# A change to a kernel

A Trainium2 kernel in raw Bass. Each change is traced through the code before it is run; then its result is given, and at the end why.

## The inputs

From the reference program:

~~~python
kernel_name = 'mk_decoder_postln_d2_seqx_r8_a44d4e'
~~~

The reference program's inputs, by name, type and shape:

~~~text
x: float32 [32, 128, 128]
ctx_1024: float32 [32, 128, 128]
mask_BxS2_bk0: bool [32, 128]
mask_Bx1xSxS2_ik1: int32 [32, 1, 128, 128]
L0_attn_Wk: float32 [128, 128]
L0_attn_Wv: float32 [128, 128]
L0_attn_Wr: float32 [128, 128]
L0_attn_Wo: float32 [128, 128]
L0_attn_spatial_decay: float32 [128]
L0_attn_spatial_first: float32 [128]
L0_attn_mix_k: float32 [128]
L0_attn_mix_v: float32 [128]
L0_attn_mix_r: float32 [128]
L0_xattn_sa_wq: float32 [128, 1024]
L0_xattn_sa_wk: float32 [128, 1024]
L0_xattn_sa_wv: float32 [128, 1024]
L0_xattn_sa_wo: float32 [1024, 128]
L0_xattn_sa_bo: float32 [128]
L0_xattn_ca_wq: float32 [128, 1024]
L0_xattn_ca_wk: float32 [128, 1024]
L0_xattn_ca_wv: float32 [128, 1024]
L0_xattn_ca_wo: float32 [1024, 128]
L0_xattn_ca_bo: float32 [128]
L0_xattn_ln1_g: float32 [128]
L0_xattn_ln1_b: float32 [128]
L0_xattn_ln2_g: float32 [128]
L0_xattn_ln2_b: float32 [128]
L0_xattn_ln3_g: float32 [128]
L0_xattn_ln3_b: float32 [128]
L0_xattn_fc1_w: float32 [128, 512]
L0_xattn_fc1_b: float32 [512]
L0_xattn_fc2_w: float32 [512, 128]
L0_xattn_fc2_b: float32 [128]
L0_ffn_norm_weight: float32 [128]
L0_ffn_gate_w: float32 [8, 128]
L0_ffn_w1: float32 [8, 256, 128]
L0_ffn_b1: float32 [8, 256]
L0_ffn_w2: float32 [8, 128, 256]
L0_ffn_b2: float32 [8, 128]
L1_attn_Wq: float32 [128, 128]
L1_attn_bq: float32 [128]
L1_attn_Wk: float32 [128, 128]
L1_attn_bk: float32 [128]
L1_attn_Wv: float32 [128, 128]
L1_attn_bv: float32 [128]
L1_attn_Wo: float32 [128, 128]
L1_attn_bo: float32 [128]
L1_xattn_Wq: float32 [128, 128]
L1_xattn_bq: float32 [128]
L1_xattn_Wk: float32 [128, 128]
L1_xattn_bk: float32 [128]
L1_xattn_Wv: float32 [128, 128]
L1_xattn_bv: float32 [128]
L1_xattn_Wo: float32 [128, 128]
L1_ffn_gate_w: float32 [8, 128]
L1_ffn_w1: float32 [8, 128, 448]
L1_ffn_w2: float32 [8, 448, 128]
L1_ffn_w3: float32 [8, 128, 448]
~~~

## The kernel

This version passes the check below. Parts that the changes do not touch are left out, as marked.

~~~python
from contextlib import ExitStack
import concourse.bass as bass
from concourse import mybir
F32 = mybir.dt.float32
BF16 = mybir.dt.bfloat16
ALU = mybir.AluOpType
ACT = mybir.ActivationFunctionType
AX = mybir.AxisListType
B, T, D = 32, 128, 128
NB = 4
NIT = B // NB
W = NB * T
BANK = 512
HEADS = 16
GH = 4
NG = NB * HEADS // GH
GB = HEADS // GH
INNER, DH0 = 1024, 64
DH1 = D // HEADS
# ... lines 20 to 33 left out
def done(n, per, k):
    value = n * per + (PRIME + k)
    return max(value, 1) if type(n) is int else value
def build(nc, ins, out):
    ctx = ExitStack()
    with ctx:
        def sb(name, shape, dt=F32):
            return ctx.enter_context(nc.sbuf_tensor(name, shape, dt))
        def sem(name):
            return ctx.enter_context(nc.semaphore(name))
        bank = [ctx.enter_context(nc.psum_tensor(f"bank{i}", [128, BANK], F32)) for i in range(8)]
        X = sb("X", [128, B, D])
        C = sb("C", [128, B, D])
        H = sb("H", [128, B, D])
        X4 = X[:].rearrange("p (i b) d -> p i (b d)", b=NB)
        C4 = C[:].rearrange("p (i b) d -> p i (b d)", b=NB)
        H4 = H[:].rearrange("p (i b) d -> p i (b d)", b=NB)
        ident = sb("ident", [128, 128])
        upper = sb("upper", [128, 128], BF16)
        headmask = sb("headmask", [128, HEADS])
        cosr = sb("cosr", [128, DH1])
        sinr = sb("sinr", [128, DH1])
        slot = sb("slot", [128, CAP])
        rank = sb("rank", [128, 8])
        half = sb("half", [128, NB])
        lneps = sb("lneps", [128, NB])
# ... lines 60 to 63 left out
        rows = {}
# ... lines 65 to 74 left out
        w_l1 = wsmall[:, 4 * D:8 * D]
# ... lines 76 to 89 left out
        res = sb("res", [128, NB, D])
        nrm = sb("nrm", [128, NB, D])
        xb = sb("xb", [128, W])
        xs = sb("xs", [128, W])
        cs = sb("cs", [128, W])
        stats = sb("stats", [128, NB1, 6])
        mv = sb("mv", [128, NB1, 2])
        var = sb("var", [128, NB1])
        rstd = sb("rstd", [128, NB1])
# ... lines 99 to 102 left out
        class Room:
            def __init__(self):
                self.at = 0
# ... lines 106 to 116 left out
        loaded = {k: sem("loaded_" + k) for k in ("consts", "x", "rwkv", "mix", "ctx", "small", "attention", "ff", "mask", "rows",
                                                  "moe1_w13", "moe1_w2")}
        setup_done = sem("setup_done")
        stage_end = sem("stage_end")
        stored = sem("stored")
        primed = {"pe": [], "act": [], "dve": [], "pool": [], "sp": []}
        def signal(name, producer):
            primed[producer].append(sem(name))
            return primed[producer][-1]
        class rk:
            fetched = signal("rk_fetched", "pool")
            xT_ready = signal("rk_xT_ready", "pe")
            xT_sb = signal("rk_xT_sb", "act")
            shift_sb = signal("rk_shift_sb", "act")
            kvr_ready = signal("rk_kvr_ready", "pe")
            exps = signal("rk_exps", "act")
# ... lines 133 to 135 left out
            res_sum = signal("rk_res_sum", "dve")
            stats = signal("rk_stats", "dve")
            rstd = signal("rk_rstd", "pool")
            normed = signal("rk_normed", "dve")
        class at:
            xT_ready = sem("at_xT_ready")
            xT_sb = sem("at_xT_sb")
            qk_ready = sem("at_qk_ready")
            qk_sb = sem("at_qk_sb")
            v_ready = sem("at_v_ready")
            v_sb = sem("at_v_sb")
            scores = sem("at_scores")
            maxes = sem("at_maxes")
            probs = sem("at_probs")
            scaled = sem("at_scaled")
            probsT = sem("at_probsT")
            probsT_sb = sem("at_probsT_sb")
            pv = sem("at_pv")
            heads_sb = sem("at_heads_sb")
            out_ready = sem("at_out_ready")
            xb_sb = sem("at_xb_sb")
            res_sum = sem("at_res_sum")
            stats = sem("at_stats")
            rstd = sem("at_rstd")
            normed = sem("at_normed")
            gained = sem("at_gained")
            affine = sem("at_affine")
        class ff:
            fetched = signal("ff_fetched", "pool")
            xT_ready = signal("ff_xT_ready", "pe")
            xT_sb = signal("ff_xT_sb", "act")
# ... lines 167 to 169 left out
            res_sum = signal("ff_res_sum", "dve")
            xb_sb = signal("ff_xb_sb", "pool")
            stats = signal("ff_stats", "dve")
            rstd = signal("ff_rstd", "pool")
            normed = signal("ff_normed", "dve")
            affine = signal("ff_affine", "pool")
        class g0:
            stats = signal("g0_stats", "dve")
            rstd = signal("g0_rstd", "pool")
            tokens = signal("g0_tokens", "dve")
# ... lines 180 to 183 left out
            gap = signal("g0_gap", "dve")
            gap_exp = signal("g0_gap_exp", "act")
            combine = signal("g0_combine", "dve")
        class m0:
            xT_ready = signal("m0_xT_ready", "pe")
            xT_sb = signal("m0_xT_sb", "act")
            bias = signal("m0_bias", "pe")
            up = signal("m0_up", "pe")
            gelu = signal("m0_gelu", "act")
            down = signal("m0_down", "pe")
            acc = signal("m0_acc", "dve")
            stats = signal("m0_stats", "dve")
# ... lines 196 to 219 stand in the diff
            mask_in_odd = signal("lx_mask_in_odd", "sp")
            mask_f = signal("lx_mask_f", "dve")
            proj_ready = signal("lx_proj_ready", "pe")
            proj_used = signal("lx_proj_used", "act")
            qblk = signal("lx_qblk", "pool")
            scores = signal("lx_scores", "pe")
            silu = signal("lx_silu", "act")
            masked = signal("lx_masked", "dve")
            pv = signal("lx_pv", "pe")
            heads_sb = signal("lx_heads_sb", "act")
            out_ready = signal("lx_out_ready", "pe")
            out_used = signal("lx_out_used", "dve")
            stats = signal("lx_stats", "dve")
            rstd = signal("lx_rstd", "pool")
            normed = signal("lx_normed", "dve")
        class g1:
            fetched = signal("g1_fetched", "pool")
            xT_ready = signal("g1_xT_ready", "pe")
            xT_sb = signal("g1_xT_sb", "act")
# ... lines 239 to 241 left out
            exps = signal("g1_exps", "act")
# ... lines 243 to 245 left out
        class m1:
# ... lines 247 to 260 left out
            res_sum = signal("m1_res_sum", "dve")
            stats = signal("m1_stats", "dve")
            rstd = signal("m1_rstd", "pool")
            normed = signal("m1_normed", "dve")
        def prime(eng, who):
            for s in primed[who]:
                eng.sem_inc(s, PRIME)
        def carry_wait(eng):
            if eng.engine == nc.gpsimd.engine:
                nc.gpsimd.tensor_tensor(carry[:, 0:1], carry[:, 1:2], carry[:, 1:2], ALU.add)
            else:
                nc.scalar.activation(carry[:, 2:3], carry[:, 1:2], ACT.Copy)
        def end_stage(eng, n):
            eng.drain().then_inc(stage_end, 1)
            eng.wait_ge(stage_end, 4 * (n + 1))
        def norm_stats(dve, stage, src, n):
            for b in range(n):
                nc.vector.bn_stats(stats[:, b, :], src[:, b, :])
            dve.drain()
            for b in range(n):
                last = nc.vector.bn_aggr(mv[:, b, :], stats[:, b, :])
            last.then_inc(stage.stats, 1)
        def fetch(pool, stage, pairs_, read, count):
            pool.drain()
            pool.wait_ge(read, count)
            carry_wait(pool)
            for dst, src in pairs_:
                last = nc.gpsimd.tensor_copy(dst[:, :], src)
            last.then_inc(stage.fetched, 1)
        def fetching(pool, fetch_, body, base=0):
# ... lines 291 to 295 left out
        def inv_std(pool, stage, n, eps, source):
            nc.gpsimd.tensor_tensor(var[:, 0:n], source, eps, ALU.add)
            pool.drain()
            nc.gpsimd.tensor_tensor(rstd[:, 0:n], var[:, 0:n], half[:, 0:1].to_broadcast([128, n]), ALU.pow)\
                .then_inc(stage.rstd, 1)
        def normalize(dve, stage, dst, src, n):
            for b in range(n):
                last = nc.vector.tensor_scalar(dst[:, b, :], src[:, b, :], mv[:, b, 0:1], rstd[:, b:b + 1],
                                               ALU.subtract, ALU.mult)
            last.then_inc(stage.normed, 1)
        def row4(name):
            return rows[name][:, :].unsqueeze(1).to_broadcast([128, NB, D])
        def by4(ap):
            return ap.rearrange("p (b d) -> p b d", b=NB)
# ... lines 310 to 410 left out
            def body(n):
                pool.wait_ge(rk.stats, done(n, 1, 1))
                inv_std(pool, rk, NB, lneps[:, 0:NB], mv[:, 0:NB, 1])
            fetching(pool, lambda n: fetch(pool, rk, [(xs, X4[:, n, :])], rk.xT_ready, done(n, 1, 0)), body)
        def steps():
            for n in range(-1, NG + 3):
                ot = (n - GB - 1) // GB if (n - GB - 1) % GB == 0 and n > GB else None
                wo = (n - GB - 2) // GB if (n - GB - 2) % GB == 0 and n > GB + 1 else None
                yield (n, n + 1 if n + 1 < NG else None, n if 0 <= n < NG else None,
                       n - 1 if 1 <= n <= NG else None, ot, wo)
# ... lines 421 to 426 left out
        S_BANK, PT_BANK, O_BANK, W_BANK = 0, 2, 4, 6
        def softmax_pe(pe, stage, n, scores, vaug, probs, probsT_sb, heads, headsT, wo, dh, wring, hook=None):
# ... lines 429 to 466 left out
            def __init__(self, pe, stage, per, first):
                self.pe, self.stage, self.per, self.first, self.count = pe, stage, per, first, 0
            def __call__(self, n):
                if self.count < 2:
                    self.first(n, self.count)
                else:
                    self.pe.wait_ge(self.stage.out_used, done(n, self.per, self.count - 1))
                self.count += 1
                return bank[W_BANK + (self.count - 1) % 2]
        def softmax_act(act, stage, n, nmax, probs, probsT_sb, hook=None):
            def exps(g):
                act.wait_ge(stage.maxes, done(n, NG, g + 1))
                act.wait_ge(stage.probsT, done(n, NG, g - 1))
                for h in range(GH):
                    last = nc.scalar.activation(probs[g % 2][:, h, :], bank[S_BANK + g % 2][:, h * T:(h + 1) * T],
                                                ACT.Exp, bias=nmax[:, g % 4, h:h + 1])
                last.then_inc(stage.probs, 1)
# ... lines 484 to 493 left out
        def softmax_dve(dve, stage, n, nmax, recip, heads, headsT, dh, out_per, xb_, hook=None):
# ... lines 495 to 551 left out
        UNITS = 2 * B
        def need(eng, s, count):
            if count > 0:
                eng.wait_ge(s, count)
# ... lines 556 to 562 left out
            def values(u):
                need(pe, at.xT_sb, u + 1)
                return w_att[unit(u)[0]], at_xT[u % 2][:, 0, :], at_xT[u % 2][:, unit(u)[0], :]
# ... lines 566 to 578 left out
            def turn(step, place, u, g):
                need(pe, at.scaled, 4 * u + g + 1)
                o = ring(step, place)
                for h in range(GH):
                    last = nc.tensor.transpose(o[:, h * T:(h + 1) * T], at_probs[:, g, h, :], ident[:])
                last.then_inc(at.probsT, 1)
# ... lines 585 to 619 left out
            def output(step, place, u):
                wo = w_att[unit(u)[0]][3]
                need(pe, at.heads_sb, 2 * u + 2)
                for t in range(NT0):
                    last = nc.tensor.matmul(ring(step, place)[:, 0:D], at_headsT[:, t, :], wo[:, t * D:(t + 1) * D],
                                            start=(t == 0), stop=(t == NT0 - 1))
                last.then_inc(at.out_ready, 1)
# ... lines 627 to 678 left out
            def exps(u, g):
                act.wait_ge(at.maxes, 4 * u + g + 1)
                need(act, at.probsT, 4 * u - 4 + g + 1)
                for h in range(GH):
                    last = nc.scalar.activation(at_probs[:, g, h, :], bank[g][:, h * T:(h + 1) * T], ACT.Exp,
                                                bias=at_nmax[:, g, h:h + 1], accum_out=at_den[:, g, h:h + 1])
                last.then_inc(at.probs, 1)
            def project(step, place, u, piece):
                act.wait_ge(at.qk_ready, 4 * u + piece + 1)
                dst = (at_q, at_k)[piece // 2][u % 2][:, 4 * (piece % 2):4 * (piece % 2) + 4, :]
                nc.scalar.activation(dst.rearrange("p t n -> p (t n)"), ring(step, place)[:, :], ACT.Copy,
                                     scale=DH0 ** -0.5 if piece < 2 else 1.0).then_inc(at.qk_sb, 1)
            def turned(step, place, u, g):
                act.wait_ge(at.probsT, 4 * u + g + 1)
                need(act, at.pv, 2 * u)
                nc.scalar.activation(at_probsT[:, g, :, :].rearrange("p h t -> p (h t)"), ring(step, place)[:, :],
                                     ACT.Copy).then_inc(at.probsT_sb, 1)
# ... lines 696 to 724 left out
            def heads(step, place, u, half):
                dve.wait_ge(at.pv, 2 * u + half + 1)
                need(dve, at.out_ready, u)
                nc.vector.tensor_copy(at_headsT[:, 4 * half:4 * half + 4, :].rearrange("p t n -> p (t n)"),
                                      ring(step, place)[:, :]).then_inc(at.heads_sb, 1)
            def greatest(u, g):
                dve.wait_ge(at.scores, 2 * u + g // 2 + 1)
                nc.vector.tensor_reduce(at_nmax[:, g, :], bank[g][:, :].rearrange("p (h t) -> p h t", h=GH),
                                        AX.X, ALU.max, negate=True).then_inc(at.maxes, 1)
# ... lines 734 to 777 left out
            def biased(u):
                a, b = unit(u)
                need(pool, at.res_sum, u - 1)
                if a == 1:
                    pool.wait_ge(at.affine, b + 1)
                nc.gpsimd.tensor_tensor(at_xb[u % 2], (X, H)[a][:, b, :], rows[("sa_bo", "ca_bo")[a]][:, :], ALU.add)\
                    .then_inc(at.xb_sb, 1)
# ... lines 785 to 958 left out
        def router0_act(act):
            L4 = g0_logits.rearrange("p (i b) e -> p i (b e)", b=NB)
            with act.Fori(0, NIT) as n:
# ... lines 962 to 968 left out
                nc.scalar.activation(L4[:, n, :], bank[1][:, 0:NB * E0], ACT.Copy).then_inc(g0.logits_sb, 1)
            act.wait_ge(g0.gap, PRIME + 1)
            nc.scalar.activation(g0_gap, g0_gap, ACT.Exp).then_inc(g0.gap_exp, 1)
# ... lines 972 to 978 left out
        def moe0_pe(pe):
            with pe.Fori(0, NIT) as n:
                pe.wait_ge(m0.xT_sb, done(n, 2, 1))
# ... lines 982 to 985 left out
                pe.wait_ge(m0.xT_sb, done(n, 2, 2))
# ... lines 987 to 989 left out
                last.then_inc(m0.bias, 1)
# ... lines 991 to 1009 left out
        def moe0_act(act):
            c4 = combine0.rearrange("p (i b) e -> p i (b e)", b=NB)
            with act.Fori(0, NIT) as n:
                act.drain()
                act.wait_ge(m0.down, done(n, E0, 0))
                carry_wait(act)
                act.drain()
                act.wait_ge(m0.acc, done(n, E0 + 1, 0))
                carry_wait(act)
                nc.scalar.activation(m0_tT[:, :], H4[:, n, :], ACT.Copy)
                nc.scalar.activation(m0_c.rearrange("p b e -> p (b e)"), c4[:, n, :], ACT.Copy)\
                    .then_inc(m0.xT_sb, 1)
                act.wait_ge(m0.xT_ready, done(n, 1, 1))
                nc.scalar.activation(m0_cT[:, :], bank[6][0:E0, :], ACT.Copy).then_inc(m0.xT_sb, 1)
                for k in range(E0 * NH0):
# ... lines 1025 to 1028 left out
                    nc.scalar.activation(m0_h[e % 2][:, t, :], bank[k % 4][:, :], ACT.Gelu,
                                         bias=cols["b1"][:, k:k + 1]).then_inc(m0.gelu, 1)
        def moe0_dve(dve):
            with dve.Fori(0, NIT) as n:
                dve.wait_ge(m0.bias, done(n, 1, 1))
                nc.vector.scalar_tensor_tensor(res[:].rearrange("p b d -> p (b d)"), X4[:, n, :], 2.0,
                                               bank[7][:, :], ALU.mult, ALU.add).then_inc(m0.acc, 1)
                dve.drain()
                for e in range(E0):
                    dve.wait_ge(m0.down, done(n, E0, e + 1))
                    for b in range(NB):
                        last = nc.vector.scalar_tensor_tensor(res[:, b, :], bank[4 + e % 2][:, b * D:(b + 1) * D],
                                                              m0_c[:, b, e:e + 1], res[:, b, :], ALU.mult, ALU.add)
                    last.then_inc(m0.acc, 1)
                    dve.drain()
                norm_stats(dve, m0, res, NB)
                dve.wait_ge(m0.rstd, done(n, 1, 1))
                normalize(dve, m0, by4(X4[:, n, :]), res, NB)
                dve.drain()
        def moe0_pool(pool):
            with pool.Fori(0, NIT) as n:
# ... lines 1050 to 1073 stand in the diff
            with eng.Fori(0, (NIT - 2) // 2) as i:
                body(i * 2 + 1, 1, True, True)
# ... lines 1076 to 1252 stand in the diff
        lx_mi = [r.take(NB, T).bitcast(mybir.dt.int32) for _ in range(2)]
        lx_mf = r.take(NB, T)
        lx_mT = [r.take(NB, T) for _ in range(2)]
        lx_q = [r.take(W) for _ in range(2)]
        lx_k = [r.take(W) for _ in range(2)]
        lx_v = [r.take(NB, D) for _ in range(2)]
        lx_qblk = [r.take(HEADS, T) for _ in range(2)]
        lx_w = [r.take(GH, T) for _ in range(3)]
        lx_heads = r.take(D)
        lx_headsT = r.take(D)
        NPROJX = 6
        def projx_pe(pe, n, k):
            if k == 2:
                pe.wait_ge(lx.mask_f, done(n, 1, 1))
            pe.wait_ge(lx.proj_used, done(n, NPROJX, k))
            o = bank[6]
            if k == 0:
                pe.wait_ge(lx.fetched, done(n, 1, 1))
            if k < 2:
                for b in range(NB):
                    last = nc.tensor.transpose(o[:, b * T:(b + 1) * T], (xs, cs)[k][:, b * D:(b + 1) * D], ident[:])
            elif k == 2:
                for b in range(NB):
                    last = nc.tensor.transpose(o[:, b * T:(b + 1) * T], lx_mf[:, b, :], ident[:])
            elif k < 5:
# ... lines 1278 to 1282 left out
            last.then_inc(lx.proj_ready, 1)
        def projx_act(act, n, s, k):
            dst = (lx_xT[:, :], lx_cT[:, :], lx_mT[s].rearrange("p b t -> p (b t)"), lx_q[s][:, :], lx_k[s][:, :],
                   lx_v[s].rearrange("p b d -> p (b d)"))[k]
            act.wait_ge(lx.proj_ready, done(n, NPROJX, k + 1))
            if k in (3, 4):
                bias = cols[("l1x_bq", "l1x_bk")[k - 3]]
                last = nc.scalar.activation(dst, bank[6][:, :], ACT.Identity, bias=bias[:, 0:1])
            else:
                last = nc.scalar.activation(dst, bank[6][:, :], ACT.Copy)
            last.then_inc(lx.proj_used, 1)
# ... lines 1294 to 1296 left out
        def stepsx():
            for n in range(-1, NG + 4):
                ot = (n - GB - 1) // GB if (n - GB - 1) % GB == 0 and n > GB else None
                wo = (n - GB - 2) // GB if (n - GB - 2) % GB == 0 and n > GB + 1 else None
                yield n, (n + 1 if n + 1 < NG else None), (n - 1 if 1 <= n <= NG else None), ot, wo
        PROJ_X = list(range(3, 3 + NPROJX))
        def attnx_pe(pe):
            def body(n, s, behind, ahead):
                used = 0
                for step, g_s, g_v, b_ot, b_wo in stepsx():
                    if g_s is not None:
# ... lines 1308 to 1310 left out
                        pe.wait_ge(lx.silu, done(n, NG, g_s - 1))
                        nc.tensor.matmul(bank[S_BANK + g_s % 2][:], lx_k[s][:, b * T:(b + 1) * T],
                                         lx_qblk[b % 2][:, (g_s % GB) * GH:(g_s % GB + 1) * GH, :]
                                         .rearrange("p h t -> p (h t)"), start=True, stop=True)\
                            .then_inc(lx.scores, 1)
                    if g_v is not None:
                        b = g_v // GB
                        pe.wait_ge(lx.masked, done(n, NG, g_v + 1))
                        if g_v % GB == 0:
                            pe.wait_ge(lx.heads_sb, done(n, 2 * NB, 2 * b - 2))
# ... lines 1321 to 1325 left out
                        last.then_inc(lx.pv, 1)
                    if b_ot is not None:
                        pe.wait_ge(lx.heads_sb, done(n, 2 * NB, 2 * b_ot + 1))
                        pe.wait_ge(lx.out_used, done(n, NB, b_ot))
                        nc.tensor.transpose(bank[7][:, 0:128], lx_heads[:, :], ident[:])\
                            .then_inc(lx.out_ready, 1)
# ... lines 1332 to 1338 left out
        def attnx_act(act):
            def body(n, s, behind, ahead):
# ... lines 1341 to 1360 left out
        def attnx_dve(dve):
# ... lines 1362 to 1369 left out
            def body(n, s, behind, ahead):
# ... lines 1371 to 1394 left out
            def first():
                mask(0, 0)
                v_bias(0, 0)
# ... lines 1398 to 1411 left out
            def first():
                fetchx(0)
                qblk(0, 0, 0, done(0, NG, 0))
# ... lines 1415 to 1648 left out
        def moe1_pool(pool):
            def inv(n):
                pool.wait_ge(m1.stats, done(n, 1, 1))
                inv_std(pool, m1, NB1, lneps[:, 0:1].to_broadcast([128, NB1]), mv[:, 0:NB1, 1])
            def body(n):
# ... lines 1654 to 1672 left out
        N_CONST, N_MIX, N_SMALL, N_FF, N_ROWS = 6, 5, 4, 6, len(rows) + len(cols) - 5
        @blk.sync
        def _(sp):
# ... lines 1676 to 1712 left out
            load(w_l1[:, 0:QKV], ins["l1_wqkv"], "small")
            load(w_l1[:, QKV:QKV + D], ins["l1_wo"], "small")
            load(w_l1x, ins["l1x_w"].rearrange("n c o -> c n o"), "small")
            load(gate1[:, :], ins["gate1"], "small")
# ... lines 1717 to 1724 left out
            for k, t in loaded.items():
# ... lines 1726 to 1729 left out
        def _(pool):
            prime(pool, "pool")
            nc.gpsimd.memset(half[:, :], -0.5)
            nc.gpsimd.memset(lneps[:, :], LN_EPS)
# ... lines 1734 to 1748 left out
            pool.wait_ge(loaded["x"], 16)
            rwkv_pool(pool)
            end_stage(pool, 0)
            end_stage(pool, 1)
            pool.wait_ge(loaded["rows"], 16 * N_ROWS)
            pool.wait_ge(loaded["consts"], 16 * N_CONST)
            pool.wait_ge(loaded["ctx"], 16)
            attention_pool(pool)
            end_stage(pool, 2)
            ffn_pool(pool)
            end_stage(pool, 3)
            router0_pool(pool)
# ... lines 1761 to 1769 stand in the diff
            end_stage(pool, 7)
            router1_pool(pool)
            end_stage(pool, 8)
            moe1_pool(pool)
        @blk.tensor
        def _(pe):
            prime(pe, "pe")
            pe.wait_ge(loaded["consts"], 16 * N_CONST)
            pe.wait_ge(loaded["x"], 16)
            pe.wait_ge(setup_done, 3)
            rwkv_pe(pe)
            end_stage(pe, 0)
            end_stage(pe, 1)
            pe.wait_ge(loaded["attention"], 16 * 8)
            pe.wait_ge(loaded["ctx"], 16)
            attention_pe(pe)
            end_stage(pe, 2)
            pe.wait_ge(loaded["ff"], 16 * N_FF)
# ... lines 1788 to 1793 left out
            pe.wait_ge(loaded["small"], 16 * N_SMALL)
# ... lines 1795 to 1800 left out
            pe.wait_ge(loaded["moe1_w13"], 32)
            pe.wait_ge(loaded["moe1_w2"], 16)
            moe1_pe(pe)
        @blk.scalar
        def _(act):
            prime(act, "act")
            act.wait_ge(loaded["mix"], 16 * N_MIX)
            act.wait_ge(setup_done, 1)
            nc.scalar.activation(rk_ewc, cols["decay"][:, :], ACT.Exp, scale=1.0 / T)
            nc.scalar.activation(rk_u, cols["first"][:, :], ACT.Copy, scale=1.0 / T)
            act.drain()
            nc.scalar.activation(rk_ew[:, :, 1:T], rk_ew[:, :, 1:T], ACT.Identity, bias=rk_ewc[:, 0:1])
# ... lines 1813 to 1816 left out
            act.wait_ge(loaded["rows"], 16 * N_ROWS)
# ... lines 1818 to 1833 left out
        def _(dve):
            prime(dve, "dve")
            dve.wait_ge(loaded["mix"], 16 * N_MIX)
            dve.wait_ge(loaded["rwkv"], 16)
            dve.wait_ge(setup_done, 1)
            dve.wait_ge(loaded["mask"], 64)
# ... lines 1840 to 1924 left out
~~~

## The check

Each version is built for the chip and then run in the instruction-level simulator with its race detector on. The run must end, and the outputs must be finite and agree with the reference within bounds. A version can fail by a data race, a semaphore race, a deadlock, NaN or inf, wrong values, a read of memory that it has not written, or a refusal by the build. The simulator fills memory that was never written with NaN and refuses most reads of bytes that still belong to an earlier tile.

## Change 1, to the kernel above

~~~diff
--- before.py
+++ after.py
@@ -196,24 +196,32 @@
             rstd = signal("m0_rstd", "pool")
             normed = signal("m0_normed", "dve")
         class l1:
-            fetched = signal("l1_fetched", "pool")
-            proj_ready = signal("l1_proj_ready", "pe")
-            proj_used = signal("l1_proj_used", "dve")
-            roped = signal("l1_roped", "pool")
-            kblk = signal("l1_kblk", "pool")
-            scores = signal("l1_scores", "pe")
-            maxes = signal("l1_maxes", "dve")
-            probs = signal("l1_probs", "act")
-            probsT = signal("l1_probsT", "pe")
-            probsT_sb = signal("l1_probsT_sb", "act")
-            pv = signal("l1_pv", "pe")
-            heads_sb = signal("l1_heads_sb", "dve")
-            out_ready = signal("l1_out_ready", "pe")
-            out_used = signal("l1_out_used", "dve")
-            xb_sb = signal("l1_xb_sb", "pool")
-            stats = signal("l1_stats", "dve")
-            rstd = signal("l1_rstd", "pool")
-            normed = signal("l1_normed", "dve")
+            tables = sem("l1_tables")
+            tables_ready = sem("l1_tables_ready")
+            tables_sb = sem("l1_tables_sb")
+            tables_w = sem("l1_tables_w")
+            turned = sem("l1_turned")
+            xT_sb = sem("l1_xT_sb")
+            recipT_sb = sem("l1_recipT_sb")
+            qk = sem("l1_qk")
+            turned_halves = sem("l1_turned_halves")
+            kblk = sem("l1_kblk")
+            scores = sem("l1_scores")
+            maxes = sem("l1_maxes")
+            probs = sem("l1_probs")
+            recips = sem("l1_recips")
+            probsT = sem("l1_probsT")
+            probsT_act = sem("l1_probsT_act")
+            probsT_dve = sem("l1_probsT_dve")
+            pv = sem("l1_pv")
+            heads_sb = sem("l1_heads_sb")
+            v = sem("l1_v")
+            v_sb = sem("l1_v_sb")
+            out_ready = sem("l1_out_ready")
+            xb_sb = sem("l1_xb_sb")
+            res_sum = sem("l1_res_sum")
+            stats = sem("l1_stats")
+            rstd = sem("l1_rstd")
         class lx:
             fetched = signal("lx_fetched", "pool")
             mask_in_even = signal("lx_mask_in_even", "sp")
@@ -1050,24 +1058,35 @@
                 pool.wait_ge(m0.stats, done(n, 1, 1))
                 inv_std(pool, m0, NB, lneps[:, 0:NB], mv[:, 0:NB, 1])
         r = Room()
-        l1_xT = r.take(W)
-        l1_qk = r.take(NB, 2 * D)
-        l1_c = r.take(NB, 2 * D)
-        l1_s = r.take(NB, 2 * D)
-        l1_rot = r.take(NB, 2 * D)
-        l1_q = [r.take(W) for _ in range(2)]
-        l1_k = [r.take(W) for _ in range(2)]
-        l1_v = [r.take(NB, HEADS, DH1 + 1) for _ in range(2)]
-        l1_kblk = [r.take(HEADS, T) for _ in range(2)]
-        l1_probs = [r.take(GH, T) for _ in range(2)]
-        l1_probsT = [r.take(GH, T) for _ in range(2)]
-        l1_heads = [r.take(D)] * 2
-        l1_headsT = r.take(1, 128)
-        l1_nmax = r.take(4, GH)
-        l1_recip = r.take(2, GH)
-        OUT1 = NB * 2
-        NPROJ1 = 1 + NB + 2
+        QUAD = 4
+        HD = DH1 // 2
+        l1_plain = r.take(4, D)
+        l1_turn = r.take(2, D)
+        l1_trig = r.take(4, T)
+        l1_bias = r.take(4)
+        l1_slot = r.take(QUAD)
+        l1_wturned = r.take(2, D)
+        l1_expand = r.take(D, parts=HEADS)
+        l1_xT = [r.take(T) for _ in range(3)]
+        l1_half = [r.take(2, 2, T) for _ in range(2)]
+        l1_qk = [r.take(2, T) for _ in range(2)]
+        l1_kblk = [r.take(QUAD, T) for _ in range(2)]
+        l1_v = [r.take(QUAD, D) for _ in range(3)]
+        l1_probs = [r.take(QUAD, QUAD, T) for _ in range(2)]
+        l1_probsT = [r.take(QUAD, QUAD, T) for _ in range(2)]
+        l1_nmax = [r.take(QUAD, QUAD) for _ in range(2)]
+        l1_den = [r.take(HEADS) for _ in range(2)]
+        l1_recip = [r.take(HEADS) for _ in range(2)]
+        l1_recipT = r.take(T, parts=HEADS)
+        l1_headsT = r.take(D)
+        l1_xb = [r.take(D) for _ in range(2)]
+        l1_res = [r.take(D) for _ in range(2)]
+        l1_stats = r.take(6)
+        l1_mv = [r.take(2) for _ in range(2)]
+        l1_var = r.take(1)
+        l1_rstd = [r.take(1) for _ in range(2)]
         QKV = 3 * D
+        TURNED_ON_DVE = 2
         def pairs(eng, first, body):
             first()
             body(0, 0, False, True)
@@ -1076,177 +1095,247 @@
                 body(i * 2 + 2, 0, True, True)
             body(NIT - 1, 1, True, False)
         STATS_STEP, NORM_STEP = 0, 3
-        PROJ_STEPS = [0, 1, 2, 3, 4, 10, 11]
-        def proj1_pe(pe, n, k):
-            if k > NB:
-                pe.wait_ge(l1.roped, done(n, 1, 1))
-            pe.wait_ge(l1.proj_used, done(n, NPROJ1, k))
-            o = bank[6]
-            if k == 0:
-                pe.wait_ge(l1.fetched, done(n, 1, 1))
-            if k == 0:
-                for b in range(NB):
-                    last = nc.tensor.transpose(o[:, b * T:(b + 1) * T], xs[:, b * D:(b + 1) * D], ident[:])
-            elif k <= NB:
-                b = k - 1
-                last = nc.tensor.matmul(o[:, 0:QKV], l1_xT[:, b * T:(b + 1) * T], w_l1[:, 0:QKV],
-                                        start=True, stop=True)
+        def ring1(b, g):
+            return bank[4 + (4 * b + g) % 2]
+        def turned1(eng, b, g):
+            if b < 0:
+                return
+            if g == TURNED_ON_DVE:
+                eng.wait_ge(l1.probsT_dve, b + 1)
             else:
-                j = k - NB - 1
-                for b in range(NB):
-                    last = nc.tensor.transpose(o[:, b * T:(b + 1) * T], l1_rot[:, b, j * D:(j + 1) * D], ident[:])
-            last.then_inc(l1.proj_ready, 1)
-        def proj1_dve(dve, n, s, k):
-            o = bank[6]
-            if k == 1:
-                dve.wait_ge(l1.roped, done(n, 1, 0))
-            dve.wait_ge(l1.proj_ready, done(n, NPROJ1, k + 1))
-            if k == 0:
-                last = nc.vector.tensor_copy(l1_xT[:, :], o[:, :])
-            elif k <= NB:
-                b = k - 1
-                nc.vector.tensor_tensor(l1_qk[:, b, :], o[:, 0:2 * D], rows["l1_bqkv"][:, 0:2 * D], ALU.add)
-                last = nc.vector.tensor_tensor(l1_v[s][:, b, :, 0:DH1],
-                                               o[:, 2 * D:3 * D].rearrange("p (h d) -> p h d", d=DH1),
-                                               rows["l1_bqkv"][:, 2 * D:3 * D].rearrange("p (h d) -> p h d", d=DH1),
-                                               ALU.add)
-            elif k == NB + 1:
-                last = nc.vector.tensor_scalar(l1_q[s][:, :], o[:, :], DH1 ** -0.5, None, ALU.mult)
-            else:
-                last = nc.vector.tensor_copy(l1_k[s][:, :], o[:, :])
-            last.then_inc(l1.proj_used, 1)
-        class OutRing1:
-            def __init__(self, pe, stage, per):
-                self.pe, self.stage, self.per, self.count = pe, stage, per, 0
-            def __call__(self, n):
-                self.pe.wait_ge(self.stage.out_used, done(n, self.per, self.count))
-                self.count += 1
-                return bank[7]
+                eng.wait_ge(l1.probsT_act, 3 * b + (0, 1, None, 2)[g] + 1)
         def attn1_pe(pe):
-            def body(n, s, behind, ahead):
-                def scores(g):
-                    b = g // GB
-                    if g % GB == 0:
-                        pe.wait_ge(l1.kblk, done(n, NB, b + 1))
-                    nc.tensor.matmul(bank[S_BANK + g % 2][:], l1_q[s][:, b * T:(b + 1) * T],
-                                     l1_kblk[b % 2][:, (g % GB) * GH:(g % GB + 1) * GH, :]
-                                     .rearrange("p h t -> p (h t)"), start=True, stop=True)\
-                        .then_inc(l1.scores, 1)
-                def hook(step):
-                    if ahead and step in PROJ_STEPS:
-                        proj1_pe(pe, n + 1, PROJ_STEPS.index(step))
-                softmax_pe(pe, l1, n, scores, l1_v[s], l1_probs, l1_probsT, l1_heads, l1_headsT,
-                           w_l1[:, QKV:QKV + D], DH1, OutRing1(pe, l1, OUT1), hook)
-            def first():
-                for k in range(NPROJ1):
-                    proj1_pe(pe, 0, k)
-            pairs(pe, first, body)
+            def tables():
+                pe.wait_ge(l1.tables, 1)
+                for k in range(4):
+                    nc.tensor.transpose(bank[4][:, k * T:(k + 1) * T], l1_plain[:, k, :], ident[:])
+                for k in range(2):
+                    nc.tensor.transpose(bank[5][:, k * T:(k + 1) * T], l1_turn[:, k, :], ident[:])
+                nc.tensor.transpose(bank[5][0:HEADS, 2 * T:3 * T], headmask[:, :], ident[:]).then_inc(l1.tables_ready, 1)
+            def tokens(t):
+                need(pe, l1.v_sb, min(t, B - 1) + 1)
+                need(pe, l1.res_sum, t - 1)
+                need(pe, l1.xT_sb, min(t + 2, B))
+                if t + 2 < B:
+                    last = nc.tensor.transpose(bank[7][:, 0:T], X[:, t + 2, :], ident[:])
+                if 1 <= t <= B:
+                    pe.wait_ge(l1.recips, t)
+                    last = nc.tensor.transpose(bank[7][0:HEADS, T:2 * T], l1_recip[(t - 1) % 2], ident[:])
+                last.then_inc(l1.turned, 1)
+            def project(b):
+                xT = l1_xT[b % 3]
+                pe.wait_ge(l1.xT_sb, b + 1)
+                need(pe, l1.turned_halves, b)
+                for k, w in enumerate((w_l1[:, 0:D], l1_wturned[:, 0, :], w_l1[:, D:2 * D], l1_wturned[:, 1, :])):
+                    last = nc.tensor.matmul(bank[6][:, k * T:(k + 1) * T], w, xT, start=True, stop=True)
+                last.then_inc(l1.qk, 1)
+            def score(b):
+                pe.wait_ge(l1.kblk, b + 1)
+                need(pe, l1.probs, QUAD * b)
+                for i in range(QUAD):
+                    p = 32 * i
+                    last = nc.tensor.matmul(bank[i][:, :], l1_qk[b % 2][p:p + 32, 0, :],
+                                            l1_kblk[b % 2][p:p + 32, :, :].rearrange("p s t -> p (s t)"),
+                                            start=True, stop=True)
+                last.then_inc(l1.scores, 1)
+            def turn(b, g):
+                pe.wait_ge(l1.probs, QUAD * b + g + 1)
+                turned1(pe, b - (g < 2), (g - 2) % 4)
+                for h in range(QUAD):
+                    last = nc.tensor.transpose(ring1(b, g)[:, h * T:(h + 1) * T], l1_probs[b % 2][:, g, h, :], ident[:])
+                last.then_inc(l1.probsT, 1)
+            def weigh(b):
+                turned1(pe, b, TURNED_ON_DVE)
+                turned1(pe, b, 3)
+                pe.wait_ge(l1.xT_sb, min(b + 3, B - 1) + 1)
+                pe.wait_ge(l1.recipT_sb, b + 1)
+                pe.wait_ge(l1.v_sb, b + 1)
+                for s in range(QUAD):
+                    for j in range(QUAD):
+                        nc.tensor.matmul(bank[7][32 * j:32 * j + 32, 0:T], l1_v[b % 3][:, s, 32 * j:32 * j + 32],
+                                         l1_probsT[b % 2][:, j, s, :], start=(s == 0), stop=(s == QUAD - 1),
+                                         skip_group_check=True)
+                nc.tensor.matmul(bank[7][:, T:2 * T], l1_expand, l1_recipT, start=True, stop=True).then_inc(l1.pv, 1)
+            def output(t):
+                if 1 <= t <= B:
+                    pe.wait_ge(l1.heads_sb, t)
+                    nc.tensor.matmul(bank[7][:, 0:D], l1_headsT, w_l1[:, QKV:QKV + D], start=True, stop=True)\
+                        .then_inc(l1.out_ready, 1)
+                if 0 <= t + 1 < B:
+                    if t < 1:
+                        pe.wait_ge(l1.xT_sb, t + 3)
+                    nc.tensor.matmul(bank[7][:, D:2 * D], l1_xT[(t + 1) % 3], w_l1[:, 2 * D:3 * D],
+                                     start=True, stop=True).then_inc(l1.v, 1)
+            tables()
+            pe.wait_ge(l1.tables_sb, 1)
+            pe.wait_ge(l1.tables_w, 1)
+            for t in range(-2, B + 1):
+                now = 0 <= t < B
+                if now:
+                    score(t)
+                if t >= 1:
+                    turn(t - 1, 3)
+                tokens(t)
+                if 0 <= t + 1 < B:
+                    project(t + 1)
+                if now:
+                    turn(t, 0)
+                if t >= 1:
+                    weigh(t - 1)
+                if now:
+                    turn(t, 1)
+                output(t)
+                if now:
+                    turn(t, 2)
         def attn1_act(act):
-            with act.Fori(0, NIT) as n:
-                softmax_act(act, l1, n, l1_nmax, l1_probs, l1_probsT)
+            def exps(b, g):
+                act.wait_ge(l1.maxes, QUAD * b + g + 1)
+                need(act, l1.probsT, QUAD * (b - 2) + g + 1)
+                for h in range(QUAD):
+                    last = nc.scalar.activation(l1_probs[b % 2][:, g, h, :], bank[g][:, h * T:(h + 1) * T], ACT.Exp,
+                                                bias=l1_nmax[b % 2][:, g, h:h + 1],
+                                                accum_out=l1_den[b % 2][:, QUAD * g + h:QUAD * g + h + 1])
+                last.then_inc(l1.probs, 1)
+            def turned(b, g):
+                act.wait_ge(l1.probsT, QUAD * b + g + 1)
+                need(act, l1.pv, b - 1)
+                nc.scalar.activation(l1_probsT[b % 2][:, g, :, :].rearrange("p h t -> p (h t)"), ring1(b, g)[:, :],
+                                     ACT.Copy).then_inc(l1.probsT_act, 1)
+            def tokens(t):
+                act.wait_ge(l1.turned, t + 3)
+                if t + 2 < B:
+                    nc.scalar.activation(l1_xT[(t + 2) % 3], bank[7][:, 0:T], ACT.Copy).then_inc(l1.xT_sb, 1)
+                if 1 <= t <= B:
+                    need(act, l1.pv, t - 1)
+                    nc.scalar.activation(l1_recipT, bank[7][0:HEADS, T:2 * T], ACT.Copy).then_inc(l1.recipT_sb, 1)
+            for t in range(-2, B + 1):
+                now = 0 <= t < B
+                if t >= 1:
+                    turned(t - 1, 3)
+                tokens(t)
+                if now:
+                    exps(t, 0)
+                    exps(t, 1)
+                    turned(t, 0)
+                    exps(t, 2)
+                    turned(t, 1)
+                    exps(t, 3)
         def attn1_dve(dve):
-            def body(n, s, behind, ahead):
-                def hook(step):
-                    if ahead and step - 1 in PROJ_STEPS:
-                        proj1_dve(dve, n + 1, 1 - s, PROJ_STEPS.index(step - 1))
-                    if behind and step == STATS_STEP:
-                        norm_stats(dve, l1, res, NB)
-                    if behind and step == NORM_STEP:
-                        norm1(n - 1)
-                softmax1_dve(dve, l1, n, l1_nmax, l1_recip, l1_heads, l1_headsT, hook)
-            def norm1(n):
-                dve.wait_ge(l1.rstd, done(n, 1, 1))
-                normalize(dve, l1, by4(X4[:, n, :]), res, NB)
-                dve.drain()
-            def first():
-                for k in range(NPROJ1):
-                    proj1_dve(dve, 0, 0, k)
-            pairs(dve, first, body)
-            norm_stats(dve, l1, res, NB)
-            norm1(NIT - 1)
-        def softmax1_dve(dve, stage, n, nmax, recip, heads, headsT, hook):
-            used = 0
-            for step, g_s, g_t, g_v, b_ot, b_wo in steps():
-                if g_s is not None:
-                    dve.wait_ge(stage.scores, done(n, NG, g_s + 1))
-                    nc.vector.tensor_reduce(nmax[:, g_s % 4, :],
-                                            bank[S_BANK + g_s % 2][:, :].rearrange("p (h t) -> p h t", h=GH),
-                                            AX.X, ALU.max, negate=True).then_inc(stage.maxes, 1)
-                hook(step)
-                if g_v is not None:
-                    dve.wait_ge(stage.pv, done(n, NG, g_v + 1))
-                    if g_v % GB == 0:
-                        b = g_v // GB
-                        dve.wait_ge(stage.out_ready, done(n, OUT1, b * 2 - 1 if b else 0))
-                    o = bank[O_BANK + g_v % 2][:, 0:GH * (DH1 + 1)].rearrange("p (h d) -> p h d", h=GH)
-                    nc.vector.reciprocal(recip[:, g_v % 2, :], o[:, :, DH1])
-                    dve.drain()
-                    q = g_v % GB
-                    nc.vector.tensor_tensor(
-                        heads[0][:, q * GH * DH1:(q + 1) * GH * DH1].rearrange("p (h d) -> p h d", h=GH),
-                        o[:, :, 0:DH1], recip[:, g_v % 2, :].unsqueeze(2).to_broadcast([128, GH, DH1]), ALU.mult)\
-                        .then_inc(stage.heads_sb, 1)
-                if b_ot is not None:
-                    dve.wait_ge(stage.out_ready, done(n, OUT1, used + 1))
-                    nc.vector.tensor_copy(headsT[:, 0, :], bank[7][:, 0:128]).then_inc(stage.out_used, 1)
-                    used += 1
-                if b_wo is not None:
-                    dve.wait_ge(stage.out_ready, done(n, OUT1, used + 1))
-                    if b_wo == 0:
-                        dve.wait_ge(stage.xb_sb, done(n, 1, 1))
-                    nc.vector.tensor_tensor(res[:, b_wo, :], bank[7][:, 0:D], xb[:, b_wo * D:(b_wo + 1) * D],
-                                            ALU.add).then_inc(stage.out_used, 1)
-                    used += 1
+            def greatest(b, g):
+                dve.wait_ge(l1.scores, b + 1)
+                nc.vector.tensor_reduce(l1_nmax[b % 2][:, g, :], bank[g][:, :].rearrange("p (h t) -> p h t", h=QUAD),
+                                        AX.X, ALU.max, negate=True).then_inc(l1.maxes, 1)
+            def recip(b):
+                dve.wait_ge(l1.probs, QUAD * (b + 1))
+                need(dve, l1.turned, b + 2)
+                nc.vector.reciprocal(l1_recip[b % 2], l1_den[b % 2]).then_inc(l1.recips, 1)
+            def turned(b):
+                dve.wait_ge(l1.probsT, QUAD * b + TURNED_ON_DVE + 1)
+                need(dve, l1.pv, b - 1)
+                nc.vector.tensor_copy(l1_probsT[b % 2][:, TURNED_ON_DVE, :, :].rearrange("p h t -> p (h t)"),
+                                      ring1(b, TURNED_ON_DVE)[:, :]).then_inc(l1.probsT_dve, 1)
+            def rope(b):
+                dve.wait_ge(l1.qk, b + 1)
+                need(dve, l1.kblk, b - 1)
+                for k in range(4):
+                    last = nc.vector.scalar_tensor_tensor(l1_half[b % 2][:, k // 2, k % 2, :],
+                                                          bank[6][:, k * T:(k + 1) * T], l1_bias[:, k:k + 1],
+                                                          l1_trig[:, k, :], ALU.add, ALU.mult)
+                last.then_inc(l1.turned_halves, 1)
+            def heads(b):
+                dve.wait_ge(l1.pv, b + 1)
+                need(dve, l1.out_ready, b)
+                nc.vector.tensor_copy(l1_headsT, bank[7][:, 0:T])
+                dve.drain()
+                nc.vector.tensor_tensor(l1_headsT, bank[7][:, T:2 * T], l1_headsT, ALU.mult).then_inc(l1.heads_sb, 1)
+            def values(b):
+                dve.wait_ge(l1.v, b + 1)
+                need(dve, l1.pv, b - 2)
+                for s in range(QUAD):
+                    spot = (l1_v[b % 3][:, s, :], bank[7][:, D:2 * D], rows["l1_bqkv"][:, 2 * D:3 * D])
+                    dst, src, bias = (ap.rearrange("p (j c) -> p j c", c=32)[:, :, DH1 * s:DH1 * (s + 1)] for ap in spot)
+                    last = nc.vector.tensor_tensor(dst, src, bias, ALU.add)
+                last.then_inc(l1.v_sb, 1)
+            def residual(b):
+                dve.wait_ge(l1.out_ready, b + 1)
+                dve.wait_ge(l1.v, min(b + 3, B))
+                dve.wait_ge(l1.xb_sb, b + 1)
+                nc.vector.tensor_tensor(l1_res[b % 2], bank[7][:, 0:D], l1_xb[b % 2], ALU.add).then_inc(l1.res_sum, 1)
+                dve.drain()
+                nc.vector.bn_stats(l1_stats, l1_res[b % 2])
+                dve.drain()
+                nc.vector.bn_aggr(l1_mv[b % 2], l1_stats).then_inc(l1.stats, 1)
+            def normal(b):
+                dve.wait_ge(l1.rstd, b + 1)
+                nc.vector.tensor_scalar(X[:, b, :], l1_res[b % 2], l1_mv[b % 2][:, 0:1], l1_rstd[b % 2][:, 0:1],
+                                        ALU.subtract, ALU.mult)
+            bias = rows["l1_bqkv"]
+            halves = [ap.rearrange("p (h g d) -> p h g d", g=2, d=HD) for ap in
+                      (bias[:, 0:D], bias[:, D:2 * D], l1_plain[:, 1, :], l1_plain[:, 3, :], l1_turn[:, 1, :])]
+            cos_, sin_ = (ap[:, 0:HD].unsqueeze(1).to_broadcast([128, HEADS, HD]) for ap in (cosr, sinr))
+            nc.vector.tensor_copy(l1_plain[:, 0, :], bias[:, 0:D])
+            nc.vector.tensor_copy(l1_plain[:, 2, :], bias[:, D:2 * D])
+            cos2 = l1_turn[:, 0, :].rearrange("p (h g d) -> p h g d", g=2, d=HD)
+            for g in range(2):
+                nc.vector.tensor_copy(halves[2][:, :, g, :], halves[0][:, :, 1 - g, :])
+                nc.vector.tensor_copy(halves[3][:, :, g, :], halves[1][:, :, 1 - g, :])
+                nc.vector.tensor_copy(cos2[:, :, g, :], cos_)
+                last = nc.vector.tensor_scalar(halves[4][:, :, g, :], sin_, 1.0 if g else -1.0, None, ALU.mult)
+            last.then_inc(l1.tables, 1)
+            nc.vector.tensor_reduce(l1_slot, headmask[:, :].rearrange("p (i s) -> p s i", s=QUAD), AX.X, ALU.max)
+            for v in l1_v:
+                nc.vector.memset(v, 0.0)
+            dve.wait_ge(l1.tables_ready, 1)
+            for k in range(4):
+                nc.vector.tensor_copy(l1_bias[:, k:k + 1], bank[4][:, k * T:k * T + 1])
+                nc.vector.tensor_scalar(l1_trig[:, k, :], bank[5][:, (k % 2) * T:(k % 2 + 1) * T],
+                                        DH1 ** -0.5 if k < 2 else 1.0, None, ALU.mult)
+            nc.vector.tensor_copy(l1_expand, bank[5][0:HEADS, 2 * T:3 * T]).then_inc(l1.tables_sb, 1)
             dve.drain()
+            for t in range(-1, B + 2):
+                now = 0 <= t < B
+                if 1 <= t <= B:
+                    recip(t - 1)
+                    turned(t - 1)
+                if now:
+                    greatest(t, 0)
+                    greatest(t, 1)
+                if 0 <= t + 1 < B:
+                    rope(t + 1)
+                if now:
+                    greatest(t, 2)
+                    greatest(t, 3)
+                if t >= 2:
+                    normal(t - 2)
+                if 1 <= t <= B:
+                    heads(t - 1)
+                    residual(t - 1)
+                if 0 <= t + 1 < B:
+                    values(t + 1)
         def attn1_pool(pool):
-            def rope(n):
-                pool.wait_ge(l1.proj_used, done(n, NPROJ1, 1 + NB))
-                pool.wait_ge(l1.proj_ready, done(n, NPROJ1, 0))
-                qk = l1_qk.rearrange("p b (h d) -> p (b h) d", d=DH1)
-                nh = NB * 2 * HEADS
-                c, s, o = (t.rearrange("p b (h d) -> p (b h) d", d=DH1) for t in (l1_c, l1_s, l1_rot))
-                nc.gpsimd.tensor_tensor(c, qk, cosr[:, :].unsqueeze(1).to_broadcast([128, nh, DH1]), ALU.mult)
-                nc.gpsimd.tensor_tensor(s, qk, sinr[:, :].unsqueeze(1).to_broadcast([128, nh, DH1]), ALU.mult)
+            def biased(b):
+                need(pool, l1.res_sum, b - 1)
+                nc.gpsimd.tensor_tensor(l1_xb[b % 2], X[:, b, :], rows["l1_bo"][:, :], ALU.add).then_inc(l1.xb_sb, 1)
+            def keys(b):
+                pool.wait_ge(l1.turned_halves, b + 1)
+                need(pool, l1.scores, b - 1)
+                nc.gpsimd.tensor_tensor(l1_qk[b % 2], l1_half[b % 2][:, :, 0, :], l1_half[b % 2][:, :, 1, :], ALU.add)
                 pool.drain()
-                m = DH1 // 2
-                nc.gpsimd.tensor_tensor(o[:, :, 0:m], c[:, :, 0:m], s[:, :, m:DH1], ALU.subtract)
-                nc.gpsimd.tensor_tensor(o[:, :, m:DH1], c[:, :, m:DH1], s[:, :, 0:m], ALU.add)\
-                    .then_inc(l1.roped, 1)
+                nc.gpsimd.tensor_tensor(l1_kblk[b % 2], l1_qk[b % 2][:, 1, :].unsqueeze(1).to_broadcast([128, QUAD, T]),
+                                        l1_slot[:, :].unsqueeze(2).to_broadcast([128, QUAD, T]), ALU.mult)\
+                    .then_inc(l1.kblk, 1)
+            def inv(b):
+                pool.wait_ge(l1.stats, b + 1)
+                nc.gpsimd.tensor_tensor(l1_var, l1_mv[b % 2][:, 1:2], lneps[:, 0:1], ALU.add)
                 pool.drain()
-            def kblk(n, s, b, free):
-                if b == 0:
-                    pool.wait_ge(l1.proj_used, done(n, NPROJ1, NPROJ1))
-                pool.wait_ge(l1.scores, free)
-                nc.gpsimd.tensor_tensor(l1_kblk[b % 2],
-                                        l1_k[s][:, b * T:(b + 1) * T].unsqueeze(1).to_broadcast([128, HEADS, T]),
-                                        headmask[:, :].unsqueeze(2).to_broadcast([128, HEADS, T]), ALU.mult)\
-                    .then_inc(l1.kblk, 1)
-            def body(n, s, behind, ahead):
-                if ahead:
-                    fetch1(n + 1)
-                kblk(n, s, 1, done(n, NG, 0))
+                nc.gpsimd.tensor_tensor(l1_rstd[b % 2], l1_var, half[:, 0:1], ALU.pow).then_inc(l1.rstd, 1)
                 pool.drain()
-                pool.wait_ge(l1.stats, done(n, 1, 0))
-                carry_wait(pool)
-                if behind:
-                    inv_std(pool, l1, NB, lneps[:, 0:NB], mv[:, 0:NB, 1])
-                nc.gpsimd.tensor_tensor(by4(xb[:, :]), by4(X4[:, n, :]), row4("l1_bo"), ALU.add)\
-                    .then_inc(l1.xb_sb, 1)
-                kblk(n, s, 2, done(n, NG, GB))
-                if ahead:
-                    rope(n + 1)
-                kblk(n, s, 3, done(n, NG, 2 * GB))
-                if ahead:
-                    kblk(n + 1, 1 - s, 0, done(n, NG, 3 * GB))
-            def fetch1(n):
-                fetch(pool, l1, [(xs, X4[:, n, :])], l1.proj_ready, done(n, NPROJ1, 1 - NPROJ1))
-            def first():
-                fetch1(0)
-                rope(0)
-                kblk(0, 0, 0, done(0, NG, 0))
-            pairs(pool, first, body)
-            pool.wait_ge(l1.stats, done(NIT, 1, 0))
-            inv_std(pool, l1, NB, lneps[:, 0:NB], mv[:, 0:NB, 1])
+            for t in range(-1, B + 1):
+                if 0 <= t + 1 < B:
+                    keys(t + 1)
+                    biased(t + 1)
+                if t >= 1:
+                    inv(t - 1)
         r = Room()
         lx_xT = r.take(W)
         lx_cT = r.take(W)
@@ -1761,9 +1850,13 @@
             end_stage(pool, 4)
             moe0_pool(pool)
             end_stage(pool, 5)
-            for v in l1_v:
-                nc.gpsimd.memset(v[:, :, :, DH1], 1.0)
-            pool.drain()
+            turned_w = [w.rearrange("p (n h g d) -> p n h g d", n=2, g=2, d=HD) for w in
+                        (l1_wturned.rearrange("p n d -> p (n d)"), w_l1[:, 0:2 * D])]
+            pool.wait_ge(loaded["small"], 16 * N_SMALL)
+            for n in range(2):
+                for g in range(2):
+                    last = nc.gpsimd.tensor_copy(turned_w[0][:, n, :, g, :], turned_w[1][:, n, :, 1 - g, :])
+            last.then_inc(l1.tables_w, 1)
             attn1_pool(pool)
             end_stage(pool, 6)
             attnx_pool(pool)
~~~

### Trace

1. Hunks.
- Hunk 1: class `l1` trades primed `signal`s for 26 plain `sem`s starting at 0.
- Hunk 2: new Room layout with `l1_xT` ×3, `l1_v` ×3, and most other buffers ×2; `l1_var`, `l1_stats`, `l1_headsT`, `l1_recipT` single.
- Hunk 3: the four `attn1_*` streams become loops unrolled over t. Banks 0-3 hold scores, 4/5 tables and `ring1`, 6 projections, 7 tokens, recipT, heads, output and v.
- Hunk 4: Pool drops the ones memset, builds `l1_wturned` and increments `tables_w`.

2. Room space: the old layout had 4×1024 + 2×2048 (`l1_kblk`) floats and more. The new one has 4×2048 for probs/probsT plus about 8000 floats. That is roughly 16600 against 13500 floats. Room's size is in lines left out. Semaphores grow by 8; the total cannot be formed from the printed lines.

3. Score row tiles: `p = 32*i` and the output is `bank[i]`, so each row tile has its own bank. In `weigh`, the column tiles `bank[7][32*j:32*j+32, 0:T]` carry `start=(s == 0)`. The Trainium skill, "PSUM — Partial Sum Buffer", states that the first-matmul flag clears bits only in the quadrants written, and that groups in different quadrants of a bank are independent. The expand matmul with `start=True` comes after all sixteen, and it clears bits rather than data. Closed.

4. Bank 7, PE `tokens(t)` write. It waits for `v_sb >= min(t,31)+1`, `res_sum >= t-1` and `xT_sb >= min(t+2,32)`.
- At t=5 this means values(5), residual(3) and the xT copy of token 6 are done.
- Those are the last DVE readers from step 4. heads(3) fed output(4), which residual(3) waited on.
- At t=-2 all three counts are ≤ 0 and `need` skips them.
- `last` is defined for every t from -2 to 32: the first branch covers t<30, the second covers 1..32.

5. Bank 7, `weigh(t-1)`. With b=4 it waits for `xT_sb >= 8`, the copy of token 7 made in ACT tokens(5), and for `recipT_sb >= 5`. Both ACT reads are therefore complete. At b=31 it needs `xT_sb >= 32`, which is the total. No ACT/PE collision.

6. Bank 7, `output(t)`.
- It waits for `heads_sb >= t`, so both DVE reads in heads(t-1) are finished. The second read follows `dve.drain()`.
- The v matmul follows in PE order.
- For t=-1 it waits `xT_sb >= 2` and for t=0 `xT_sb >= 3`; these are the ACT copies of the same step.
- residual(b) waits `l1.v >= min(b+3,32)`. The v increments run b=0..31 from t=-1, so at t=b+1 the value b+3 is v of token b+2, issued in that same output. DVE therefore never reads while PE writes v.
- values(0) at t=-1 reads D:2D after `v >= 1`, and PE tokens(0) waits `v_sb >= 1`.
- Could ACT tokens(t) overlap DVE values(t)? PE tokens(t) waited `v_sb >= t+1` first, so no.
- PE tokens(-1) versus ACT tokens(-2): `xT_sb >= 1` closes it.

7. Banks 0-3.
- score(b) waits `probs >= 4b`. Every exps(b-1,g) waited on its maxes, so the DVE reads are done as well.
- Exps(b,g) reads bank g after `maxes >= 4b+g+1`, and DVE has by then finished its read of bank g.
- `l1_nmax[b%2]` is rewritten after `scores >= b+1`, which lies behind `probs >= 4b`.
- `l1_den[b%2]` is rewritten by exps(b+2). Its chain is maxes(b+2), which comes later on DVE than recip(b). A second chain exists: exps(b+2,0) follows ACT tokens(b+2), whose `turned` wait lies behind PE's `recips >= b+2`. Closed.

8. Ring banks: `ring1` is `4 + g%2`.
- turn(b,0) waits for the copy of (b-1,2): `probsT_dve >= b`.
- turn(b,1) waits for (b-1,3): `probsT_act >= 3(b-1)+3`.
- turn(b,2) waits for (b,0): 3b+1. turn(b,3) waits for (b,1): 3b+2.
- ACT increments in the order 0,1,3 per token, which matches.
- For b=0 the table reads of banks 4/5 are closed by `pe.wait_ge(l1.tables_sb, 1)`, which is on the last DVE read.

9. Deadlock, middle step t.
- PE tokens(t) needs `recips >= t`. recip(t-1) needs `probs >= 4t` and `turned >= t+1`. The value t+1 is tokens(t-2), already done.
- The reader of `l1_recip[(t-1)%2]` from token t-3 is tokens(t-2), whose count is t+1. Exact.
- DVE turned(t-1) needs turn(t-1,2), the last PE item of step t-1.
- score(t) needs `kblk >= t+1`, from Pool keys(t) after rope(t) in DVE step t-1.
- Pool step t: keys(t+1), then biased(t+1), which needs `res_sum >= t`, that is residual(t-1) in DVE step t. Residual(t-1) needs `xb_sb >= t`, given earlier. inv(t-1) follows.
- normal(t-2) in DVE step t needs inv(t-2) from Pool step t-1, whose own wait is only for residual(t-2).
- ACT exps(t,2) precedes turned(t,1). PE turn(t,1) needs only `probs >= 4t+2`. No cycle.

10. Bank 6 and the rope buffers.
- project(b) waits `turned_halves >= b`.
- rope(b) waits `kblk >= b-1`, so keys(b-2) has read `l1_half`.
- keys(b) waits `scores >= b-1`, so score(b-2) has read `l1_qk` and `l1_kblk`.
- `l1_slot` is written on DVE with no semaphore of its own. The `dve.drain()` before the loop precedes rope(0), and keys waits on rope. The same drain covers the `l1_v` memsets, `l1_bias` and `l1_trig`.
- `l1_xT[(t+2)%3]` overwrites token t-1. Its readers, project(t-1) and v(t-1), lie in PE step t-2, before the tokens(t) transpose.

11. Same-engine hazards on DVE.
- `l1_headsT` is rewritten after `out_ready >= b`.
- `l1_stats` is read by bn_aggr(b) and rewritten by bn_stats(b+1), with drains between them.
- `l1_res[b%2]` is read by normal(b) in step b+2 and rewritten by residual(b+2) in step b+3, with the drain in heads between them. `l1_mv` is likewise covered.
- `l1_rstd[b%2]` is rewritten by inv(b+2) after `stats >= b+3`, which comes after those drains.
- normal(b) writes `X[:, b, :]` after biased(b) and the token transpose, through residual's waits.
- `l1_var` has drains in inv.
- `l1_xb[b%2]`: `res_sum >= b-1` covers residual(b-2).
- The setup writes of `l1_plain` and `l1_turn` are disjoint, and the increment sits on the last one.

12. Values.
- Head 4i+s occupies rows 32i+8s. `l1_slot[p,s]` is the max over i of `headmask[p,4i+s]`, which selects slot s.
- `l1_den` index 4g+h matches.
- `l1_v[:, s]` holds columns 32j+8s only, with zeros elsewhere, so the sum over s fills heads^T.
- Rope: the old code gave `o[0:m]=c[0:m]-s[m:]`. The new code multiplies the swapped projection by -sin for g=0 and +sin for g=1, which agrees if `cosr` and `sinr` repeat their halves. Their loading is not printed.
- `l1_trig[k]` is cos for even k and sin for odd k, scaled for q.
- `l1_bias` takes column 0 of the transposed row-broadcast bias.
- Pool reads no PSUM, and each DVE instruction has at most one PSUM input.

13. Every traced access has an ordering line, and the counts agree at both ends. The riskiest new access is residual's read of bank 7 beside the v matmul, closed by `dve.wait_ge(l1.v, min(b + 3, B))`. The open points are Room capacity, the semaphore total, whether `cosr` and `sinr` repeat their halves, and the row tile at partition 96; none is decided by the printed lines. The version is expected to pass.

Verdict before the run: it passes the check (chance of passing: 66 in 100).

### Result

The version passed the check. It also gave the right result on a Trainium2 chip.

## Why change 1 passed

A near version failed with a data race:

~~~text
PsumBankConflict: PSUM bank conflict (core 0): DVE READ(bank7) and the earlier PE WRITE(bank7) both use PSUM bank 7, partitions 0-31, and nothing orders them: the earlier instruction is PE instruction #6237 and engine DVE is only synchronized with PE instructions through #6236.
Prior Instruction I-9407 :  PE Matmult out=[dt.float32@bank7_set+128:[[512, 128], [1, 128]]] in=[dt.float32@wsmall_set+768:[[1536, 128], [1, 128]], dt.float32@work_set+1928:[[18000, 128], [1, 128]]] start_tensor_calc=True stop_tensor_calc=True tile_size=(128, 128) tile_position=(0, 0)  update:S[l1_v]++1
[cut]
~~~

From that version to this one:

~~~diff
--- before.py
+++ after.py
@@ -1259,4 +1259,5 @@
             def residual(b):
                 dve.wait_ge(l1.out_ready, b + 1)
+                dve.wait_ge(l1.v, min(b + 3, B))
                 dve.wait_ge(l1.xb_sb, b + 1)
                 nc.vector.tensor_tensor(l1_res[b % 2], bank[7][:, 0:D], l1_xb[b % 2], ALU.add).then_inc(l1.res_sum, 1)
~~~

The weakest place is bank 7 in `output(t)`. PE writes the projection to `bank[7][:, 0:D]` and increments `l1.out_ready`. It then writes v to `bank[7][:, D:2 * D]` and increments `l1.v`. `residual(b)` reads only `0:D`, but the Trainium skill, "PSUM — Partial Sum Buffer", states that two engines in one bank and quadrant collide even at different columns.

`dve.wait_ge(l1.v, min(b + 3, B))` orders them. Token 0's v is count 1, so count b+3 is token b+2, issued in the same `output(b+1)`. For b = 30 and 31 no v matmul follows, and the cap 32 is the total.

The near version lacks that wait. Its prior instruction, I-9407, writes `bank7_set+128`, updates `l1_v` and reads `wsmall_set+768`, which is 4·128 + 2·128, that is `w_l1[:, 2 * D:3 * D]`. Offset `work_set+1928` equals 1672 floats of tables plus 2·128. That is `l1_xT[2]` if Room packs from 0 without padding, so likely token 2 at t=1.

The printed part of the message does not name the DVE instruction. The add in `residual` is the only DVE read of bank 7 that lacks a wait covering the v matmul in the near version: `heads` waits on the later `l1.pv` and `values` waits on `l1.v`. With token 2 it is `residual(0)`. DVE is synchronized only through #6236 and v is #6237, which fits `output`, where the `out_ready` matmul is issued directly before the v matmul. The near version on a chip: not run.

The trace in hindsight. Step 6 decided it: it counted `l1.v >= min(b+3,32)` to the v matmul of the same `output`, the wait the near version lacks.

Step 2 has false sums. "about 8000 floats" is 7029, and "roughly 16600 against 13500" is 15221 against 14232, unpadded. Step 9 is wrong that `turn(t,1)` "needs only" `probs >= 4t+2`: through `turned1` it also waits for `probsT_act >= 3t`, as step 8 counts. ACT gives that count in `turned(t - 1, 3)`, the first item of its step t, so there is still no cycle.

Step 2 rested on the left-out `Room` lines. The pass shows the layout fits, and the message prints a `work_set` row of 18000. Step 12 assumed repeated halves in `cosr` and `sinr`, whose loading is not printed; the correct outputs bear out its rope algebra. The chip result settles the row tile at partition 96.

To carry over. When a change packs several matmul outputs into one PSUM bank, check that each VectorE or ScalarE read waits for every PE write to that bank and quadrant that can still be in flight. That includes a write to other columns issued right after the matmul whose semaphore the reader waits on.
